# A change to a kernel

A Trainium2 kernel in raw Bass. Each change is traced through the code before it is run; then its result is given, and at the end why.

## The inputs

From the reference program:

~~~python
kernel_name = 'mk_adaln_d1_jaxref_r4_04c994'
~~~

The reference program's inputs, by name, type and shape:

~~~text
L0_attn_hidden_states: float32 [4, 512, 512]
L0_attn_Wq: float32 [512, 384]
L0_attn_Wk: float32 [512, 384]
L0_attn_Wv: float32 [512, 768]
L0_attn_Wa: float32 [512, 6]
L0_attn_Wb: float32 [512, 6]
L0_attn_Wg: float32 [512, 768]
L0_attn_Wo: float32 [768, 512]
L0_attn_conv_wq: float32 [384, 4]
L0_attn_conv_wk: float32 [384, 4]
L0_attn_conv_wv: float32 [768, 4]
L0_attn_A_log: float32 [6]
L0_attn_dt_bias: float32 [6]
L0_attn_norm_weight: float32 [128]
L0_ffn_w_gate: float32 [2048, 512]
L0_ffn_w_up: float32 [2048, 512]
L0_ffn_w_down: float32 [512, 2048]
L0_c: float32 [4, 512]
L0_wmod: float32 [512, 3072]
~~~

## The kernel

This version passes the check below. Parts that the changes do not touch are left out, as marked.

~~~python
import numpy as np
import concourse.bass as bass
from concourse import mybir
NB, SEQ, D, H, DK, DV, FF = 4, 512, 512, 6, 64, 128, 2048
NS = SEQ // 128
HEADS = [0, 2, 4, 1, 3, 5]
EPS = 1e-5
NT1 = 19
CONSTS = ["ident", "SG", "LE", "CH0", "CH1", "BO", "ON", "EP"]
def constants():
    i = np.arange(128)
    r, c = i[:, None], i[None, :]
    same = (r // 64) == (c // 64)
    m = {
        "ident": r == c,
        "SG": (r > c) & same,
        "LE": (r <= c) & same,
        "CH0": (r < 64) & (c >= 0),
        "CH1": (r >= 64) & (c >= 0),
        "BO": same,
        "ON": np.full((128, 128), 1.0 / 128),
        "EP": np.full((128, 128), EPS * DK),
# ... lines 23 to 31 left out
class Eng:
    def __init__(self, sem, serial=False):
        self.sem, self.n, self.q, self.seen, self.serial = sem, 0, [], {}, serial
    def wait(self, *toks):
        for t in toks:
            if t is None:
                continue
            if isinstance(t, (list, tuple)) and t and isinstance(t[0], (list, tuple)):
                self.wait(*t)
                continue
            if not t:
                continue
            sem, v = t
            if self.seen.get(id(sem), 0) < v:
                self.seen[id(sem)] = v
                self.q.append(lambda e, sem=sem, v=v: e.wait_ge(sem, v))
    def op(self, fn, *waits, inc=True):
        self.wait(*waits)
        if self.serial:
            self.wait((self.sem, self.n))
        if not inc:
            self.q.append(fn)
            return None
        self.n += 1
        self.q.append(lambda e: fn(e).then_inc(self.sem, 1))
        return (self.sem, self.n)
    def run(self, e):
        for f in self.q:
            f(e)
class Slot:
    def __init__(self, sem):
        self.sem, self.n = sem, 0
    def start(self, eng, out, in_, *waits):
        eng.wait(*waits)
        self.n += 16
        eng.q.append(lambda e: e.dma_start(out, in_).then_inc(self.sem, 16))
        return (self.sem, self.n)
class Ring:
    def __init__(self, n):
        self.n, self.i, self.free = n, -1, [[] for _ in range(n)]
    def take(self):
        self.i = (self.i + 1) % self.n
        return self.i, self.free[self.i]
def build(nc, x, W1, cw, dtb, alog, nw, Wo, cT, wmod, wg, cst, out):
    f32, f32r = mybir.dt.float32, mybir.dt.float32r
    ALU, ACT = mybir.AluOpType, mybir.ActivationFunctionType
    names = [0]
    def at(off, shape, dt=f32):
        names[0] += 1
        n = 4
        for s in shape[1:]:
            n *= s
        assert off % 32 == 0 and off + n <= 229216, (off, n)
        return nc.alloc_sbuf_tensor_at(f"t{names[0]}", shape, dt, offset=off)
    class Map:
        def __init__(self, base):
            self.p = base
        def new(self, shape, dt=f32):
            n = 4
            for s in shape[1:]:
                n *= s
            t = at(self.p, shape, dt)
            self.p += (n + 31) // 32 * 32
            return t
    scrU = nc.dram_tensor("scrU", (16, 128, 15, 128), f32).ap()
    scrA = nc.dram_tensor("scrA", (NS, 96, 32, 32), f32).ap()
    scrP = nc.dram_tensor("scrP", (NS, 96, 32, 32), f32).ap()
    scrX = nc.dram_tensor("scrX", (16, 128, D), f32).ap()
    M = Map(16384)
    NC_ = len(CONSTS) * 128
    cs = M.new([128, NC_ + 512 + 8])
    C = {n: cs[:, i * 128:(i + 1) * 128] for i, n in enumerate(CONSTS)}
# ... lines 104 to 112 left out
    EX = M.new([128, NS, 4, 24])
    GC = M.new([128, NS, 2, NB, 3])
# ... lines 115 to 117 left out
    P = M.new([128, NS, 24, 128])
    top = M.p
    A_ = Map(top)
# ... lines 121 to 125 left out
    Y = [A_.new([128, SEQ]) for _ in range(2)]
    O = [A_.new([128, SEQ]) for _ in range(3)]
    Am = A_.new([128, NS, 24, 32])
    GMT = A_.new([128, H, 128])
    EV = A_.new([128, H, 128])
    Ab = [A_.new([128, H, 128]) for _ in range(2)]
    p3 = top - 24 * 128 * 4
    nAps, Pps = [A_.new([96, 32, 32]), at(p3, [96, 32, 32])], [A_.new([96, 32, 32]), at(p3 + 4096, [96, 32, 32])]
    tmps = [A_.new([96, 256]), at(p3 + 8192, [96, 256])]
    assert A_.p <= 229216, A_.p
    p_off = top - NS * 24 * 128 * 4
    S_ = Map(p_off)
    wm = [S_.new([128, 4, 512]) for _ in range(2)]
    modn = S_.new([4, 6, 512])
    X = [S_.new([128, D]) for _ in range(3)]
    XN = [S_.new([128, D]) for _ in range(2)]
    HF = [S_.new([128, 4, 128]) for _ in range(2)]
# ... lines 143 to 145 left out
    w_off = a_after_h + 11 * 2048 + 24 * 512
    Wearly = [at(w_off + i * 2048, [128, 4, 128], f32r) for i in range(4)]
    WH, WL = Whi + Wearly[0:2], Wlo + Wearly[2:4]
    am_off = a_after_h + 11 * 2048
    ab = at(am_off, [12, NB * SEQ])
    zt = at(am_off + 8192, [128, 16, 12])
    z2 = at(am_off + 8192 + 768, [128, 16, H])
    z3 = at(am_off + 8192 + 768 + 384, [128, 16, H])
    B_ = Map(top)
    S = B_.new([128, NB * 3, 128])
    Sg = B_.new([128, 3, 128])
    U = [B_.new([128, 9, 128]) for _ in range(2)]
    UG = [B_.new([128, H, 128]) for _ in range(2)]
# ... lines 159 to 167 left out
    XB = [B_.new([128, D]) for _ in range(2)]
    YB = [B_.new([128, D]) for _ in range(2)]
    Woh = B_.new([128, H, D], f32r)
    wol_off = B_.p
    Wot = B_.new([128, H, D])
    Wol = at(wol_off, [128, H, D], f32r)
    gaB = B_.new([128, NB, D])
    assert B_.p <= 229216, B_.p
    c0 = Map(p_off - 3 * NB * SEQ * 4)
    SI = [c0.new([128, 512]) for _ in range(2)]
    gbB = c0.new([128, NB, D])
    XC = [c0.new([128, D]) for _ in range(2)]
    yacc2 = c0.new([128, 4, D])
    assert c0.p <= p_off
    c0 = Map(p_off)
    Graw = c0.new([128, 3, 512])
    Gb = [c0.new([128, 3, 512], f32r) for _ in range(3)]
    yacc = at(c0.p, [128, 12, D])
    assert c0.p + 12 * 2048 <= top
    c0 = Map(a_after_h)
    XNC = [c0.new([128, D]) for _ in range(2)]
    hfc_off = c0.p
    HFC = [c0.new([128, 4, 128]) for _ in range(2)]
    XC += [at(hfc_off + i * 2048, [128, D]) for i in range(2)]
    XF = [at(c0.p + i * 2048, [128, D]) for i in range(4)]
    FH = [c0.new([128, 512], f32r) for _ in range(4)]
    FL = [c0.new([128, 512], f32r) for _ in range(4)]
    GF = c0.new([128, 512])
    Gb += [c0.new([128, 3, 512], f32r) for _ in range(5)]
    assert c0.p <= 229216, c0.p
    Ghi, Glo = [Gb[0], Gb[2], Gb[4], Gb[6]], [Gb[1], Gb[3], Gb[5], Gb[7]]
    def ya(u):
        return yacc[:, u, :] if u < 12 else yacc2[:, u - 12, :]
    PSt = nc.alloc_psum_tensor("ps", [128, 8, 512], f32)
    def bank(i):
        return PSt[:, i, :]
    def pair(i):
        return PSt[:, 2 * i:2 * i + 2, 0:384].rearrange("p a (m t) -> p a m t", m=3)
    def heads(t):
        return t.rearrange("p (a m) t -> p a m t", a=2)
    nsem = [0]
    def sem():
        nsem[0] += 1
        return nc.alloc_semaphore(f"s{nsem[0]}")
    PE, V, SC, SY = (Eng(sem()) for _ in range(4))
    G = Eng(sem(), serial=True)
    def slots(n):
        return [Slot(sem()) for _ in range(n)]
    def bc(ap, axis, shape):
        return ap.unsqueeze(axis).broadcast_to(shape)
    def mm(o, l, r, start, stop, last=False, *waits):
        return PE.op(lambda e: e.matmul(o, l, r, start=start, stop=stop, skip_group_check=True), *waits, inc=last)
    def mm3(o, lh, ll, rh, rl, first, stop, last=False):
        mm(o, lh, rh, first, False)
        mm(o, ll, rh, False, False)
        return mm(o, lh, rl, False, stop, last)
    def tr(o, i, idn, last=False, *waits):
        return PE.op(lambda e: e.transpose(o, i, idn), *waits, inc=last)
    def act(o, i, f, *waits, **k):
        return SC.op(lambda e: e.activation(o, i, f, **k), *waits)
    def tt(E, o, a, b, op, *waits):
        return E.op(lambda e: e.tensor_tensor(o, a, b, op), *waits)
    def ts(E, o, a, s1, s2, o1, o2, *waits):
        if s2 is None:
            return E.op(lambda e: e.tensor_scalar(o, a, s1, None, o1), *waits)
        return E.op(lambda e: e.tensor_scalar(o, a, s1, s2, o1, o2), *waits)
    def stt(o, a, s, b, o1, o2, *waits):
        return V.op(lambda e: e.scalar_tensor_tensor(o, a, s, b, o1, o2), *waits)
    def cp(E, o, i, *waits):
        return E.op(lambda e: e.tensor_copy(o, i), *waits)
    SC.q.append(lambda e: e.preload_act_table_set("silu_and_others"))
    k_c, k_cw, k_nw, k_dt, k_al, k_cT, k_id = slots(7)
    x_slots = slots(3)
    x_ring = Ring(3)
    def load_x(u):
        s, b = u // 4, u % 4
        r, free = x_ring.take()
        return r, x_slots[r].start(SY, X[r][:, :], x[b, s * 128:(s + 1) * 128, :], free)
    order = [s * 4 + b for b in range(4) for s in range(4)]
    xl = [load_x(order[0]), load_x(order[1])]
    t_id = k_id.start(SY, cs[:, 0:128], cst[:, 0:128])
    t_ep = k_c.start(SY, cs[:, NC_ + 512:NC_ + 520], cst[:, NC_ + 512:NC_ + 520])
    t_cT = k_cT.start(SY, cTt[:, :, :], cT)
    wm_slots = slots(2)
    wm_ring = Ring(2)
    t_wm = []
    def load_mod(i):
        r, free = wm_ring.take()
        t_wm.append((r, wm_slots[r].start(SY, wm[r][:, :, :], wmod[:, :, i * 512:(i + 1) * 512], free)))
    load_mod(0)
    load_mod(1)
    t_cst = Slot(sem()).start(SY, cs[:, 128:NC_ + 512], cst[:, 128:NC_ + 512])
    xl.append(load_x(order[2]))
    t_cw = k_cw.start(SY, cwt[:, :, :], cw)
    t_nw = k_nw.start(SY, nwt[:, :], nw)
# ... lines 263 to 265 left out
    WSEQ = [0, 1, 2, 3] + [4 + n for n in tiles]
    w_slots = slots(2)
    w_ring = Ring(2)
    wh_ring = Ring(4)
    def load_w(j):
        r, free = w_ring.take()
        return r, w_slots[r].start(SY, Wraw[r][:, :, :], W1[WSEQ[j]], free)
# ... lines 273 to 277 left out
    def split_w(j, ld):
        r, t = ld
        h, free = wh_ring.take()
        a = act(WH[h][:, :, :], Wraw[r][:, :, :], ACT.Copy, t, free)
        b = tt(V, WL[h][:, :, :], Wraw[r][:, :, :], WH[h][:, :, :].bitcast(f32), ALU.subtract, a, free)
        w_ring.free[r] = [b]
        return h, b
    def mod_rows(i):
        r, t = t_wm[i]
        bk = 6 + i % 2
        PE.wait(t, t_silu, bfree[bk])
        for k in range(4):
            tk = mm(bank(bk)[0:4, :], cTt[:, k, :], wm[r][:, k, :], k == 0, k == 3, k == 3)
        wm_ring.free[r] = [tk]
# ... lines 292 to 296 left out
        return tm
    def mod_cols(i, dst, tm):
        PE.wait(tm, t_id, bfree[6])
        for k in range(4):
            tk = tr(bank(6)[:, k * 4:k * 4 + 4], modn[:, i, k * 128:(k + 1) * 128], ident[0:4, 0:4], k == 3)
        t = cp(V, modT[:, dst, :, :].rearrange("p k b -> p (k b)"), bank(6)[:, 0:16], tk)
        bfree[6] = [t]
        return t
# ... lines 305 to 307 left out
    def rstd(u, src, t_src):
        n = u % 2
        a = V.op(lambda e: e.bn_stats(st6[:, n, :], src), t_src, st_free[n])
        a = V.op(lambda e: e.bn_aggr(mv[:, u, :], st6[:, n, :]), a)
        st_free[n] = [a]
        l = act(rs[:, u:u + 1], mv[:, u, 1:2], ACT.Ln, a, bias=epsc)
        return act(rs[:, u:u + 1], rs[:, u:u + 1], ACT.Exp, l, scale=-0.5)
    def norms(us, src, stats, XNs, HFs, i_sh, i_sc, t_mod, ring, base, res):
        N, st = len(us), {}
        for n in range(N + 4):
            if n >= 4:
                u, o = us[n - 4], st[n - 4]
                c = (u % 4) * SEQ + (u // 4) * 128
                lo = tt(G, Hlo[:, :, c:c + 128], HFs[o["m"]][:, :, :], Hhi[:, :, c:c + 128].bitcast(f32),
                        ALU.subtract, o["hi"])
                hf_free[o["m"]] = [lo]
                res[u] = lo
            if n >= 3 and n - 3 < N:
                u, o = us[n - 3], st[n - 3]
                b, m = u % 4, n % 2
                c = b * SEQ + (u // 4) * 128
                hs = []
                for k in range(4):
                    i_, o_ = bank(o["bk"])[:, k * 128:(k + 1) * 128], HFs[m][:, k, :]
                    s1, s2 = modT[:, i_sc, k, b:b + 1], modT[:, i_sh, k, b:b + 1]
                    if n % 2:
                        hs.append(ts(V, o_, i_, s1, s2, ALU.mult, ALU.add, o["tk"], t_mod, hf_free[m]))
                    else:
                        hs.append(act(o_, i_, ACT.Identity, o["tk"], t_mod, hf_free[m], scale=s1, bias=s2))
                ring.free[o["r"]] = [hs[3]]
                o["hi"] = act(Hhi[:, :, c:c + 128], HFs[m][:, :, :], ACT.Copy, hs[3])
                o["m"] = m
            if n >= 2 and n - 2 < N:
                o = st[n - 2]
                m = n % 2
                o["r"], free = ring.take()
                o["bk"] = base + o["r"]
                PE.wait(o["xn"], free, t_id)
                for k in range(4):
                    tk = tr(bank(o["bk"])[:, k * 128:(k + 1) * 128], XNs[m][:, k * 128:(k + 1) * 128], ident, k == 3)
                xn_free[m] = [tk]
                o["tk"] = tk
            if n >= 1 and n - 1 < N:
                u, o = us[n - 1], st[n - 1]
                m = (n + 1) % 2
                o["xn"] = ts(V, XNs[m][:, :], o["x"], mv[:, u, 0:1], rs[:, u:u + 1], ALU.subtract, ALU.mult, o["l"],
                             xn_free[m])
                o["rd"].append(o["xn"])
            if n < N:
                xt, t, rd = src(n)
                st[n] = {"x": xt, "l": rstd(us[n], xt, [t, t_ep]) if stats else t, "rd": rd}
            yield
    wl = [load_w(0), load_w(1)]
    def src_x(n):
        r, t = xl[n]
        rd = []
        x_ring.free[r] = rd
        return X[r][:, :], t, rd
    t_hn = {}
    n_ring = Ring(2)
    t_m = []
    def norm_x():
        for n, _ in enumerate(norms(order, src_x, True, XN, HF, 0, 1, t_m, n_ring, 4, t_hn)):
            if 3 <= n + 2 < 16:
                xl.append(load_x(order[n + 2]))
            yield
    nrm = norm_x()
    next(nrm)
    next(nrm)
    m0, m1 = mod_rows(0), mod_rows(1)
    t_m += [mod_cols(0, 0, m0), mod_cols(1, 1, m1)]
    for _ in range(6):
        next(nrm)
    load_mod(2)
    load_mod(3)
    def late_mods(early):
        tms = early + [mod_rows(4), mod_rows(5)]
        t_sb, t_cb = mod_cols(3, 2, tms[1]), mod_cols(4, 3, tms[2])
        for n, i in ((0, 2), (1, 5)):
            src = modn[:, i, :]
            a = stt(gnat[:, n, :], src, -1.0, src, ALU.mult, ALU.max, tms[i - 2])
            a = ts(V, gnat[:, n, :], gnat[:, n, :], 0.25, None, ALU.max, None, a)
            c_ = ts(V, sgn[:, n, :], src, 0.0, 2.0, ALU.is_ge, ALU.mult, a)
            c_ = ts(V, sgn[:, n, :], sgn[:, n, :], -1.0, None, ALU.add, None, c_)
            t = tt(V, gnat[:, n, :], gnat[:, n, :], sgn[:, n, :], ALU.mult, c_)
        return t_sb, t_cb, t
    pr = Ring(4)
    def project(h, tw, b):
        i, free = pr.take()
        PE.wait(free, tw, t_hn[12 + b])
        c = slice(b * SEQ, (b + 1) * SEQ)
        for k in range(4):
            t = mm3(bank(i), WH[h][:, k, :], WL[h][:, k, :], Hhi[:, k, c], Hlo[:, k, c], k == 0, k == 3, k == 3)
        return i, t
    y_ring, o_ring = Ring(2), Ring(3)
    o_slots = slots(3)
    def conv(i, t, j, dst=None, between=lambda: None):
        y, free = y_ring.take() if dst is None else (None, [])
        p, yy = bank(i), Y[y] if dst is None else dst
        w = lambda n: cwt[:, j, n:n + 1]
        a = act(yy[:, :], p, ACT.Copy, t, free, t_cw, scale=w(3))
        for n in (2, 1, 0):
            d = 3 - n
            a = stt(yy[:, d:SEQ], p[:, 0:SEQ - d], w(n), yy[:, d:SEQ], ALU.mult, ALU.add, a)
            between()
        pr.free[i] = [a]
        return y, a
    t_scrU = {}
    def store_unit(o, t, tile, b):
        dst = scrU.rearrange("(s b) p j t -> b j p s t", b=4)[b, tile]
        src = O[o][:, :].rearrange("p (s t) -> p s t", s=4)
        tk = o_slots[o].start(SY, dst, src, t)
        o_ring.free[o] = [tk]
        t_scrU[(tile, b)] = tk
    def next_w(j):
        got_w = split_w(j, wl[j])
        if j + 2 < NT1:
            wl.append(load_w(j + 2))
        return got_w
    hw = [next_w(j) for j in range(4)]
    t_k = {}
    for b in range(4):
        for m in range(4):
            h, tw = hw[m]
            i, t = project(h, tw, b)
            if m == 0:
                t_ab = cp(V, ab[:, b * SEQ:(b + 1) * SEQ], bank(i)[0:12, :], t)
                pr.free[i] = [t_ab]
            else:
                _, t_k[(m - 1, b)] = conv(i, t, m - 1, kT[:, m - 1, b * SEQ:(b + 1) * SEQ])
            next(nrm, None)
        if b == 1:
            early = [mod_rows(2), mod_rows(3)]
            load_mod(4)
            load_mod(5)
    wh_ring = Ring(2)
    wh_ring.free = [[t], [t]]
    SQ = [at(w_off, [128, 3, SEQ]), at(w_off + 6144, [128, 3, SEQ])]
    sq_free = [[t], [t]]
    SC.q.append(lambda e: e.preload_act_table_set("silu_and_others"))
    PE.wait(t_ab, t_id, t_cst, bfree[7])
    for u in range(16):
        s, b = u // 4, u % 4
        tk = tr(bank(7)[:, u * 12:u * 12 + 12], ab[:, b * SEQ + s * 128:b * SEQ + s * 128 + 128],
                ident[0:12, 0:12], u == 15)
    t_z = cp(V, zt[:, :, :].rearrange("p u c -> p (u c)"), bank(7)[:, 0:192], tk)
    bfree[7] = [t_z]
    SC.q.append(lambda e: e.preload_act_table_set("natural_log_exp_and_others"))
    sh = [128, 16, H]
    t_a = tt(V, zt[:, :, 0:6], zt[:, :, 0:6], bc(dtbt[:, :], 1, sh), ALU.add, t_z, t_dt)
    a = act(z2[:, :, :], zt[:, :, 0:6], ACT.Abs, t_a)
    a = act(z2[:, :, :], z2[:, :, :], ACT.Exp, a, scale=-1.0)
    a = act(z2[:, :, :], z2[:, :, :], ACT.Ln, a, bias=onec)
    a = stt(z3[:, :, :], zt[:, :, 0:6], 0.0, z2[:, :, :], ALU.max, ALU.add, a)
    t_g = tt(V, g[:, :, :], z3[:, :, :], bc(nexpA[:, :], 1, sh), ALU.mult, a, t_nexp)
    a = act(z2[:, :, :], zt[:, :, 6:12], ACT.Exp, a, scale=-1.0)
    a = ts(V, z2[:, :, :], z2[:, :, :], 1.0, None, ALU.add, None, a)
    t_be = V.op(lambda e: e.reciprocal(beta[:, :, :], z2[:, :, :]), a)
    t_nb = ts(V, nbeta[:, :, :], beta[:, :, :], -1.0, None, ALU.mult, None, t_be)
    t_kb, t_sq = {}, {}
    mods = {}
    setup_done = [list(t_hn.values()), xn_free, hf_free]
    def k_square(b):
        kk = kT[:, :, b * SEQ:(b + 1) * SEQ]
        a = act(kk, kk, ACT.Silu, [t_k[(m, b)] for m in range(3)])
        t_sq[b] = tt(G, SQ[b % 2][:, :, :], kk, kk, ALU.mult, a, sq_free[b % 2])
    def k_norm():
        k_square(0)
        yield
        for b in range(4):
            y = SQ[b % 2]
            kk = kT[:, :, b * SEQ:(b + 1) * SEQ]
            PE.wait(t_sq[b], t_cst, pairs.free)
            for m in range(3):
                t = mm(bank(4 + m), C["BO"], y[:, m, :], True, True, m == 2)
            SC.q.append(lambda e: e.preload_act_table_set("natural_log_exp_and_others"))
            a = act(y[:, :, :], PSt[:, 4:7, :], ACT.Ln, t)
            pairs.free = [[a], [a]]
            a = act(y[:, :, :], y[:, :, :], ACT.Exp, a, scale=-0.5)
            SC.q.append(lambda e: e.preload_act_table_set("silu_and_others"))
            t_kb[b] = tt(V, kk, kk, y[:, :, :], ALU.mult, a)
            sq_free[b % 2] = [t_kb[b]]
            if b < 3:
                k_square(b + 1)
            if b == 1:
                bfree[:] = [[a]] * 8
                mods["sb"], mods["cb"], mods["gn"] = late_mods(early)
                setup_done.append(list(mods.values()))
                pairs.free = [pairs.free[0], [a] + bfree[6] + bfree[7]]
            yield
    pairs = Ring(2)
    pairs.free = [[bfree[4], bfree[5], n_ring.free], [bfree[6], bfree[7]]]
    def pfree(i, t):
        pairs.free[i] = [t]
    ab_ring = Ring(2)
    a_slots = [slots(4), slots(4)]
    for q in (0, 64):
        t_am0 = G.op(lambda e, q=q: e.memset(Am[q:q + 32, :, :, :], 0.0), t_g, t_nb, t_z)
    t_am = {}
# ... lines 507 to 509 left out
    def decay_mult(u, GMx, free_gm):
        return tt(V, GMx[:, :, :], bc(C["SG"], 1, [128, H, 128]), bc(g[:, u, :], 2, [128, H, 128]), ALU.mult,
                  t_g, t_cst, free_gm)
    def decay_exp(a, GMx, Ex, free_e):
        p, free = pairs.take()
        PE.wait(a, free)
        for par in range(2):
            t = mm(PSt[:, 4 + 2 * p + par, 0:384], C["LE"], GMx[:, 3 * par:3 * par + 3, :], True, True, par == 1)
        e = act(heads(Ex), pair(2 + p), ACT.Exp, t, free_e)
        pfree(p, e)
        return t, e
    def sums(s):
        p, free = pairs.take()
        bk = bank(4 + 2 * p)
        rhs = g[:, 4 * s:4 * s + 4, :].rearrange("p u h -> p (u h)")
        PE.wait(free, t_g, t_cst)
        for n, w in enumerate(("LE", "SG", "CH0", "CH1")):
            t = mm(bk[:, n * 24:n * 24 + 24], C[w], rhs, n == 0, True, n == 3)
        e = act(EX[:, s, :, :].rearrange("p n h -> p (n h)"), bk[:, 0:96], ACT.Exp, t)
        pfree(p, e)
        v = EX[:, s, :, :].rearrange("p n (b a m) -> p n b a m", b=4, a=2)
        for par in range(2):
            q = slice(64 * par, 64 * par + 64)
            for c in range(2):
                a = cp(V, GC[q, s, c, :, :], v[q, 2 + c, :, par, :], e)
        w = tt(V, nbg[:, 4 * s:4 * s + 4, :].rearrange("p u h -> p (u h)"),
               nbeta[:, 4 * s:4 * s + 4, :].rearrange("p u h -> p (u h)"), EX[:, s, 0, :], ALU.mult, e, t_nb)
        t_ex[s] = w
    def inverse_1(s):
        nonlocal gm_free, ev_free
        e_free = setup_done if s < 3 else pp_free[1]
        if s == 0:
            gm_free, ev_free = [t_kb[3], t_kb[2]], [t_kb[3], t_kb[2]]
            ab_ring.free = [gm_free, gm_free]
        gf = [gm_free, ev_free, ab_ring.free[0], ab_ring.free[1]]
        gm = [decay_mult(s * 4 + b, gms[b], gf[b]) for b in range(4)]
        yield
        SC.q.append(lambda e: e.preload_act_table_set("natural_log_exp_and_others"))
        E = []
# ... lines 549 to 552 left out
        ab_ring.free = [[t], [t]]
        sums(s)
        SC.q.append(lambda e: e.preload_act_table_set("silu_and_others"))
        yield
        toks, am = [], []
        for b in range(4):
            u = s * 4 + b
            p, free = pairs.take()
            PE.wait(free, t_kb[b])
            for m in range(3):
                for par in range(2):
                    r = slice(64 * par, 64 * par + 64)
                    kk = kT[r, m, b * SEQ + s * 128:b * SEQ + s * 128 + 128]
                    t = mm(PSt[:, 4 + 2 * p + par, m * 128:m * 128 + 128], kk, kk, True, True, m == 2 and par == 1)
            i, free = ab_ring.take()
            ev = a = tt(V, heads(Ab[i][:, :, :]), pair(2 + p), heads(P[:, s, b * 6:b * 6 + 6, :]), ALU.mult, t, E[b],
                        free)
            pfree(p, a)
            a = tt(G, Ab[i][:, :, :], Ab[i][:, :, :], bc(nbeta[:, u, :], 2, [128, H, 128]), ALU.mult, a, t_nb)
            for c in range(2):
                q = slice(64 * c + 32, 64 * c + 64)
                t = cp(G, Am[q, s, b * 6:b * 6 + 6, :], Ab[i][q, :, 64 * c:64 * c + 32], a, t_am0)
            am.append(t)
            d = []
# ... lines 577 to 580 left out
            ab_ring.free[i] = [am[-1]] + d
            toks += d
            if b == 3:
                a_out[s], t_am[s] = toks, am
                t_pz[s] = G.op(lambda e: e.memset(P[:, s, :, :], 0.0), ev)
            yield
    nap_slots, pp_slots = slots(2), slots(2)
    pin_slots = slots(4)
    pp_free = [[], setup_done]
    def inverse_2(s, E, x):
        nAp, Pp, tmp = nAps[x], Pps[x], tmps[x]
        t = nap_slots[x].start(SY, nAp[:, :, :], scrA[s], a_out[s], pp_free[x])
        a = G.op(lambda e: e.memset(Pp[:, :, :], 0.0), pp_free[x])
        dg = Pp[:, :, :].rearrange("p a b -> p (a b)")[:, 0:1024:33]
        a = G.op(lambda e: e.memset(dg, 1.0), a)
        yield
        E.wait(t)
        for j in range(31):
            n, w = j + 1, 31 - j
            tm = tmp[:, 0:n * w].rearrange("p (c t) -> p c t", c=n)
            a = tt(E, tm, Pp[:, 0:n, j:j + 1].broadcast_to([96, n, w]),
                   bc(nAp[:, j + 1:32, j], 1, [96, n, w]), ALU.mult, a)
            yield
            a = tt(E, Pp[:, 0:n, j + 1:32], Pp[:, 0:n, j + 1:32], tm, ALU.add, a)
            yield
        o = pp_slots[x].start(SY, scrP[s], Pp[:, :, :], a)
        pp_free[x] = [a, o]
        din[s] = []
        for k in range(4):
            q = slice(32 * k, 32 * k + 32)
            din[s].append(pin_slots[k].start(SY, P[q, s, :, q],
                                             scrP[s, k * 24:k * 24 + 24].rearrange("h c t -> c h t"), o, t_pz[s]))
    def merge(s):
# ... lines 614 to 616 left out
        for b in range(5):
            if b:
                hb = slice(b * 6 - 6, b * 6)
                p, free = pairs.take()
                PE.wait(free, v, tT)
                for h_ in range(6):
# ... lines 623 to 625 left out
                for c in range(2):
                    q, w = slice(64 * c, 64 * c + 32), slice(64 * c + 32, 64 * c + 64)
                    src = PSt[q, 4 + 2 * p:6 + 2 * p, 0:192].rearrange("p a (m c t) -> p a m c t", m=3, c=2)[:, :, :, c, :]
                    a = cp(V, heads(P[:, s, hb, :])[q, :, :, w], src, t2, tT)
                pfree(p, a)
                t_P[(s, b - 1)] = a
            if b < 4:
                hb = slice(b * 6, b * 6 + 6)
                tT = V.op(lambda e, hb=hb: e.transpose(GMT[:, :, :], P[:, s, hb, :]), din[s], t_pz[s], gm_free)
                p, free = pairs.take()
                PE.wait(free, din[s], t_pz[s], t_am[s][b])
                for c in range(2):
# ... lines 638 to 645 left out
                pfree(p, v)
            yield
    lanes = [[(0, 1, k_norm()), (5, 1, inverse_1(0)), (11, 1, inverse_1(1)), (17, 1, inverse_1(2)), (26, 1, merge(0)),
              (35, 1, inverse_1(3)), (41, 1, merge(1)), (46, 1, merge(2)), (55, 1, merge(3))],
# ... lines 650 to 653 left out
    def begin(slot):
        for l, lane in enumerate(lanes):
            if running[l] is None and lane and lane[0][0] <= slot:
                running[l] = lane.pop(0)
            left[l] = running[l][1] if running[l] else 0
    def side(l, n=99):
        while running[l] and left[l] and n:
            left[l] -= 1
            n -= 1
            if next(running[l][2], "end") == "end":
                running[l] = None
                if lanes[l] and lanes[l][0][0] <= slot:
                    running[l] = lanes[l].pop(0)
                    left[l] += 1
    slot = 0
    SC.q.append(lambda e: e.preload_act_table_set("silu_and_others"))
    nxt = next_w(4)
    for n, tile in enumerate(tiles):
        h, tw = nxt
        for b in range(4):
            if b == 1 and n < 14:
                nxt = next_w(5 + n)
            begin(slot)
            i, t = project(h, tw, b)
            o, free = o_ring.take()
            if tile >= 9:
                a = act(O[o][:, :], bank(i), ACT.Silu, t, free)
                pr.free[i] = [a]
            else:
                y, a = conv(i, t, 3 + tile, between=lambda: side(1, 1))
                a = act(O[o][:, :], Y[y][:, :], ACT.Silu, a, free)
                y_ring.free[y] = [a]
            store_unit(o, a, tile, b)
            if b == 3:
                wh_ring.free[h] = [t]
            side(0)
            side(1)
            side(2)
            slot += 1
    while any(running) or any(lanes):
        begin(99)
        for l in range(3):
            side(l)
    t_sb, t_cb, t_gn = mods["sb"], mods["cb"], mods["gn"]
    SC.q.append(lambda e: e.preload_act_table_set("natural_log_exp_and_others"))
    allA = [(E_.sem, E_.n) for E_ in (PE, V, SC, G)] + [o_ring.free]
    stores = [t_scrU[k] for k in t_scrU]
    u_slots, u_ring, g_slots, g_ring = slots(2), Ring(2), slots(2), Ring(2)
    xb_slots, xb_ring = slots(2), Ring(2)
    ul, gl, xbl, got = {}, {}, {}, {}
    def load_u(u):
        r, free = u_ring.take()
        ul[u] = (r, u_slots[r].start(SY, U[r][:, :, :], scrU[u, :, 0:9], allA, stores, free))
    def load_g(u):
        r, free = g_ring.take()
        gl[u] = (r, g_slots[r].start(SY, UG[r][:, :, :], scrU[u, :, 9:15], allA, stores, free))
    def load_xb(u):
        s, b = u // 4, u % 4
        r, free = xb_ring.take()
        xbl[u] = (r, xb_slots[r].start(SY, XB[r][:, :], x[b, s * 128:(s + 1) * 128, :], allA, free))
    load_u(0)
    load_g(0)
    load_u(1)
    t_wo = slots(1)[0].start(SY, Wot[:, :, :], Wo, allA)
    load_g(1)
    load_xb(0)
    load_xb(1)
    for E_ in (PE, V, SC, G):
        E_.wait(allA)
    t_s0 = G.op(lambda e: e.memset(S[:, :, :], 0.0))
    t_d0 = G.op(lambda e: e.memset(dl[:, :, :], 0.0))
    def gate_rows(n, dst):
        for b in range(NB):
            p, free = pairs.take()
            bk = bank(4 + 2 * p)
            t = mm(bk, sel[:, b * 128:(b + 1) * 128], gnat[:, n, :], True, True, True, free, t_gn)
            a = act(dst[:, b, :], bk, ACT.Copy, t)
            pfree(p, a)
        return a
    def setup_b():
        o["t_ga"] = gate_rows(0, gaB)
        yield
        a = act(Wot[:, :, :], Wot[:, :, :], ACT.Copy, t_wo, t_nw, scale=nwt[:, 0:1])
        a = act(Woh[:, :, :], Wot[:, :, :], ACT.Copy, a)
        o["t_wo"] = tt(G, Wol[:, :, :], Wot[:, :, :], Woh[:, :, :].bitcast(f32), ALU.subtract, a)
        yield
    o = {}
    st = {k: [] for k in ("gmb", "eb", "kbg", "qg", "pan", "sg", "d", "o", "o2", "r", "ot", "oz", "ozs")}
    r2 = {n: Ring(2) for n in ("Kd", "Vb", "QgT", "WT", "PAT")}
    r2["Q2"] = Ring(3)
    t_S = {b: t_s0 for b in range(NB)}
    def prep(u):
# ... lines 746 to 749 left out
        ex = lambda n: EX[:, s, n, b * 6:b * 6 + 6]
        q3 = lambda bk: bk[:, 0:384].rearrange("p (m a t) -> p m a t", m=3, a=2)
        o = {}
        gm = decay_mult(u, GMb, st["gmb"])
        p, free = pairs.take()
        PE.wait(free, t_u)
        for m in range(3):
# ... lines 757 to 759 left out
        n_, free = r2["Kd"].take()
        o["Kd"] = n_
        t_kbg = tt(V, Kbg[:, :, :, :], q3(bank(4 + 2 * p)), sc_(nbg[:, u, :]), ALU.mult, t, t_ex[s], st["kbg"])
        o["t_kd"] = tt(V, Kd[n_][:, :, :, :], q3(bank(4 + 2 * p)), sc_(ex(1)), ALU.mult, free)
        t_qg = tt(V, Qg[:, :, :, :], q3(bank(5 + 2 * p)), sc_(ex(0)), ALU.mult, st["qg"])
        pfree(p, t_qg)
        n_, free = r2["Q2"].take()
        o["Q2"] = n_
        o["t_q2"] = tt(G, Q2[n_][:, :, :], U[r][:, 0:3, :], U[r][:, 0:3, :], ALU.mult, t_u, free)
        yield
        gm, e = decay_exp(gm, GMb, Eb[:, :, :], st["eb"])
        st["gmb"] = [gm]
        yield
        p, free = pairs.take()
        PE.wait(free)
        for h_ in range(6):
            t = tr(PSt[:, 4 + 2 * p + h_ // 3, (h_ % 3) * 128:(h_ % 3) * 128 + 128], U[r][:, 3 + h_, :], ident, h_ == 5)
        n_, free = r2["Vb"].take()
        o["Vb"] = n_
        o["t_vb"] = tt(V, heads(Vb[n_][:, :, :]), pair(2 + p),
                       bc(beta[:, u, :].rearrange("p (a m) -> p a m", a=2), 3, [128, 2, 3, 128]), ALU.mult, t, free)
        pfree(p, o["t_vb"])
        yield
        p, free = pairs.take()
        PE.wait(free)
        for m in range(3):
            for par in range(2):
                q = slice(64 * par, 64 * par + 64)
                t = mm(PSt[:, 4 + 2 * p + par, m * 128:m * 128 + 128], U[r][q, m, :], kT[q, m, col], True, True,
                       m == 2 and par == 1)
        u_ring.free[r] = [t, o["t_q2"]]
        if u + 2 < 16:
            load_u(u + 2)
        a_s = tt(V, heads(PAn[:, :, :]), pair(2 + p), heads(Eb[:, :, :]), ALU.mult, t, e, st["pan"])
        pfree(p, a_s)
        st["eb"] = [a_s]
        yield
        p, free = pairs.take()
        PE.wait(free, t_qg, t_kbg, t_P[(s, b)])
        for m in range(3):
# ... lines 800 to 805 left out
        n_, free = r2["QgT"].take()
        o["QgT"] = n_
        act(QgT[n_][:, :, :].rearrange("p m t -> p (m t)"), bank(4 + 2 * p)[:, 0:384], ACT.Copy, t, free)
        n_, free = r2["WT"].take()
# ... lines 810 to 813 left out
        p, free = pairs.take()
# ... lines 815 to 818 left out
        n_, free = r2["PAT"].take()
# ... lines 820 to 886 left out
        g_ring.free[gr] = [o["t_og"]]
# ... lines 888 to 891 left out
    t_x1 = {}
    def post(u):
        s, b = u // 4, u % 4
        r = got[u]
        p, free = pairs.take()
        PE.wait(free, r["t_o2"], r["t_q2"])
        for par in range(2):
            mm(PSt[:, 4 + 2 * p + par, 0:384], C["ON"], O2[:, 3 * par:3 * par + 3, :], True, False)
        for par in range(2):
            w = slice(64 * par, 64 * par + 64)
            t = mm(PSt[:, 4 + 2 * p + par, 0:384], C["EP"][w, :], Q2[r["Q2"]][w, :, :], False, True, par == 1)
        st["o2"] = [t]
        r2["Q2"].free[r["Q2"]] = [t]
        a = act(ho(R), PSt[:, 4 + 2 * p:6 + 2 * p, 0:384], ACT.Ln, t, st["r"])
        pfree(p, a)
        a = act(R[:, :, :], R[:, :, :], ACT.Exp, a, scale=-0.5)
        yield
        a = tt(V, OZ[:, :, :], OT[:, :, :], R[:, :, :], ALU.mult, a, r["t_og"], st["oz"])
        st["ot"] = [a]
        st["r"] = [a]
        hi = act(OZh[:, :, :], OZ[:, :, :], ACT.Copy, a, st["ozs"])
        yield
        lo = tt(V, OZl[:, :, :], OZ[:, :, :], OZh[:, :, :].bitcast(f32), ALU.subtract, hi, st["ozs"])
        st["oz"] = [lo]
        yield
        p, free = pairs.take()
        PE.wait(free, lo, o["t_wo"])
        for h_ in range(6):
            t = mm3(bank(4 + 2 * p), OZh[:, h_, :], OZl[:, h_, :], Woh[:, h_, :], Wol[:, h_, :], h_ == 0, h_ == 5,
                    h_ == 5)
        st["ozs"] = [t]
        xr, t_x = xbl[u]
        k, free = x1_ring.take()
        a = tt(V, YB[k][:, :], bank(4 + 2 * p), gaB[:, b, :], ALU.mult, t, o["t_ga"], free)
        pfree(p, a)
        a = tt(G, YB[k][:, :], YB[k][:, :], XB[xr][:, :], ALU.add, a, t_x)
        xb_ring.free[xr] = [a]
        yield
        t_r = rstd(u, YB[k][:, :], [a])
        t_x1[u] = x1_slots[k].start(SY, scrX[u], YB[k][:, :], a)
        x1_ring.free[k] = [t_x1[u], t_r]
        if u + 2 < 16:
            load_xb(u + 2)
        yield
    graw_slot = slots(1)[0]
    graw_free = []
    gw = Ring(4)
    def split_ff(r, t):
        nonlocal graw_free
        a = act(Ghi[r][:, :, :], Graw[:, :, :], ACT.Copy, t, gw.free[r])
        b_ = tt(V, Glo[r][:, :, :], Graw[:, :, :], Ghi[r][:, :, :].bitcast(f32), ALU.subtract, a, gw.free[r])
        graw_free = [b_]
        return b_
    def load_ff(j):
        t = graw_slot.start(SY, Graw[:, :, :], wg[j], graw_free)
        r, free = gw.take()
        return r, split_ff(r, t)
    fw = {}
    def weave(*gens):
        gens = [g_ for g_ in gens if g_ is not None]
        while gens:
            for g_ in list(gens):
                if next(g_, "end") == "end":
                    gens.remove(g_)
    weave(prep(0), setup_b())
    for u in range(17):
        weave(rec(u) if u < 16 else None, prep(u + 1) if u < 15 else None, post(u - 1) if u else None)
        if u == 8:
            p_read = (PE.sem, PE.n)
            t_graw = graw_slot.start(SY, Graw[:, :, :], wg[0], p_read)
        if u == 10:
            fw[0] = (gw.take()[0], split_ff(0, t_graw))
            fw[1] = (gw.take()[0], graw_slot.start(SY, Graw[:, :, :], wg[1], graw_free))
    allB = [(E_.sem, E_.n) for E_ in (PE, V, SC, G)] + [x1_ring.free, xb_ring.free, u_ring.free]
    for E_ in (PE, V, SC, G, SY):
        E_.wait(allB)
    SC.q.append(lambda e: e.preload_act_table_set("silu_and_others"))
    hf_free[:] = [[], []]
    xn_free[:] = [[], []]
    pairs.free = [[], []]
    xf_slots, xc_slots, xc_ring = slots(4), slots(4), Ring(4)
    def load_xc(u, *w):
        r, free = xc_ring.take()
        return r, xc_slots[r].start(SY, XC[r][:, :], scrX[u], t_x1[u], free, *w)
    xf = [xf_slots[s].start(SY, XF[s][:, :], scrX[s * 4], t_x1[s * 4]) for s in range(4)]
    xl = {}
    t_hc = {}
    f_first = []
    def src_c(n):
        rd = []
        if n < 4:
            f_first.append(rd)
            return XF[n][:, :], xf[n], rd
        r, t = xl[n]
        xc_ring.free[r] = rd
        return XC[r][:, :], t, rd
    def norm_c():
        xc_ring.n = 2
        for n, _ in enumerate(norms(order, src_c, False, XNC, HFC, 2, 3, [t_sb, t_cb], Ring(1), 7, t_hc)):
            if 4 <= n + 1 < 16:
                xl[n + 1] = load_xc(order[n + 1])
            yield
    nrm = norm_c()
    for _ in range(8):
        next(nrm)
    t_gb = gate_rows(1, gbB)
    fw[1] = (1, split_ff(1, fw[1][1]))
    gub = Ring(4)
    yb = Ring(3)
    yb.free = [[pairs.free[0]], [], [pairs.free[1]]]
    si_ring, f_ring = Ring(2), Ring(4)
    f_ring.free = [list(r_) for r_ in f_first]
    gf_free = []
    t_y = {}
    outs = []
    xo = {}
    NG = 8
    def gate_up(q, b, step):
        nonlocal gf_free
        c = slice(b * SEQ, (b + 1) * SEQ)
        fs = []
        for jj in range(2):
            w, tw = fw[2 * q + jj]
            i1, free1 = gub.take()
            i2, free2 = gub.take()
            PE.wait(free1, free2, tw, t_hc[12 + b])
            for n, i in ((0, i1), (1, i2)):
                for k in range(4):
# ... lines 1020 to 1022 left out
                if n == 0:
                    z, free = si_ring.take()
                    t_si = act(SI[z][:, :], bank(i), ACT.Silu, t, free)
                    gub.free[i] = [t_si]
            a = tt(V, GF[:, :], bank(i2), SI[z][:, :], ALU.mult, t, t_si, gf_free)
            gub.free[i2] = [a]
            si_ring.free[z] = [a]
            k, free = f_ring.take()
            hi = act(FH[k][:, :], GF[:, :], ACT.Copy, a, free)
            lo = tt(V, FL[k][:, :], GF[:, :], FH[k][:, :].bitcast(f32), ALU.subtract, hi, free)
            gf_free = [lo]
            fs.append((k, w, lo))
            step()
        return fs
    def down(q, b, fs, step):
        for s in range(4):
            u = s * 4 + b
            i, free = yb.take()
            PE.wait(free, fs[0][2], fs[1][2])
            for n, (k, w, _) in enumerate(fs):
                tk = slice(s * 128, (s + 1) * 128)
                t = mm3(bank(4 + i), FH[k][:, tk], FL[k][:, tk], Ghi[w][:, 2, :], Glo[w][:, 2, :], n == 0, n == 1,
                        n == 1)
            if q == 0:
                t_y[u] = cp(V, ya(u), bank(4 + i), t)
            else:
                t_y[u] = tt(V, ya(u), bank(4 + i), ya(u), ALU.add, t, t_y[u])
            yb.free[i] = [t_y[u]]
            if q == NG - 1:
                r, t_x = xo[u]
                a = tt(G, ya(u), ya(u), gbB[:, b, :], ALU.mult, t_y[u], t_gb)
                a = tt(G, ya(u), ya(u), XC[r][:, :], ALU.add, a, t_x)
                xc_ring.free[r] = [a]
                outs.append(Slot(sem()).start(SY, out[b, s * 128:(s + 1) * 128, :], ya(u), a))
            step()
        for k, w, _ in fs:
            f_ring.free[k] = [t]
        if b == 3:
            for k, w, _ in fs:
                gw.free[w] = [t]
    pend = None
    for q in range(NG):
        for b in range(4):
            if q == 0 and b:
                while 12 + b not in t_hc:
                    next(nrm)
            fs = gate_up(q, b, (lambda: (next(nrm, None), next(nrm, None))) if (q, b) == (0, 0) else (lambda: None))
            if pend is not None:
                down(*pend, (lambda: next(nrm, None)) if q == 0 else (lambda: None))
            pend = (q, b, fs)
            if q == NG - 1:
                for s in range(4):
                    xo[s * 4 + b] = load_xc(s * 4 + b)
            if b == 1 and q + 1 < NG:
                for j in (2 * q + 2, 2 * q + 3):
                    fw[j] = load_ff(j)
            if q == 0 and b == 3:
                for _ in nrm:
                    pass
                yb.n, yb.i = 4, 2
                yb.free.append([t_hc[15]])
                xc_ring.n, xc_ring.free = 4, xc_ring.free[0:2] + [[t_hc[15]], [t_hc[15]]]
    down(*pend, lambda: None)
    SY.wait(outs)
    with nc.Block() as block:
        @block.sync
        def _(e):
            SY.run(e)
        @block.tensor
        def _(e):
            PE.run(e)
        @block.vector
        def _(e):
            V.run(e)
        @block.scalar
        def _(e):
            SC.run(e)
        @block.gpsimd
        def _(e):
            G.run(e)
def tiles(w, n):
    return np.ascontiguousarray(w.reshape(4, 128, n, 128).transpose(2, 1, 0, 3))
def kernel(**inputs):
# ... lines 1106 to 1108 left out
    A = lambda n: v["L0_attn_" + n]
# ... lines 1110 to 1133 left out
    arrays = {k: np.ascontiguousarray(a) for k, a in arrays.items()}
    nc = bacc.Bacc("TRN2", target_bir_lowering=False, num_devices=1)
    h = {k: nc.dram_tensor("in_" + k, a.shape, mybir.dt.from_np(a.dtype), kind="ExternalInput").ap()
         for k, a in arrays.items()}
    out = nc.dram_tensor("out", (NB, SEQ, D), mybir.dt.float32, kind="ExternalOutput").ap()
# ... lines 1139 to 1143 left out
~~~

## The check

Each version is built for the chip and then run in the instruction-level simulator with its race detector on. The run must end, and the outputs must be finite and agree with the reference within bounds. A version can fail by a data race, a semaphore race, a deadlock, NaN or inf, wrong values, a read of memory that it has not written, or a refusal by the build. The simulator fills memory that was never written with NaN and refuses most reads of bytes that still belong to an earlier tile.

## Change 1, to the kernel above

~~~diff
--- before.py
+++ after.py
@@ -189,13 +189,13 @@
     hfc_off = c0.p
     HFC = [c0.new([128, 4, 128]) for _ in range(2)]
     XC += [at(hfc_off + i * 2048, [128, D]) for i in range(2)]
-    XF = [at(c0.p + i * 2048, [128, D]) for i in range(4)]
     FH = [c0.new([128, 512], f32r) for _ in range(4)]
     FL = [c0.new([128, 512], f32r) for _ in range(4)]
     GF = c0.new([128, 512])
     Gb += [c0.new([128, 3, 512], f32r) for _ in range(5)]
     assert c0.p <= 229216, c0.p
     Ghi, Glo = [Gb[0], Gb[2], Gb[4], Gb[6]], [Gb[1], Gb[3], Gb[5], Gb[7]]
+    XF = [yacc[:, i, :] for i in range(4)]
     def ya(u):
         return yacc[:, u, :] if u < 12 else yacc2[:, u - 12, :]
     PSt = nc.alloc_psum_tensor("ps", [128, 8, 512], f32)
@@ -426,10 +426,14 @@
         return got_w
     hw = [next_w(j) for j in range(4)]
     t_k = {}
+    ahead = [project(*hw[0], 0)]
     for b in range(4):
         for m in range(4):
-            h, tw = hw[m]
-            i, t = project(h, tw, b)
+            if (b, m) != (3, 3):
+                while 12 + b + (m == 3) not in t_hn:
+                    next(nrm)
+                ahead.append(project(*hw[(m + 1) % 4], b + (m == 3)))
+            i, t = ahead.pop(0)
             if m == 0:
                 t_ab = cp(V, ab[:, b * SEQ:(b + 1) * SEQ], bank(i)[0:12, :], t)
                 pr.free[i] = [t_ab]
@@ -445,6 +449,7 @@
     SQ = [at(w_off, [128, 3, SEQ]), at(w_off + 6144, [128, 3, SEQ])]
     sq_free = [[t], [t]]
     SC.q.append(lambda e: e.preload_act_table_set("silu_and_others"))
+    nxt = next_w(4)
     PE.wait(t_ab, t_id, t_cst, bfree[7])
     for u in range(16):
         s, b = u // 4, u % 4
@@ -477,6 +482,8 @@
         for b in range(4):
             y = SQ[b % 2]
             kk = kT[:, :, b * SEQ:(b + 1) * SEQ]
+            if b < 3:
+                k_square(b + 1)
             PE.wait(t_sq[b], t_cst, pairs.free)
             for m in range(3):
                 t = mm(bank(4 + m), C["BO"], y[:, m, :], True, True, m == 2)
@@ -487,8 +494,6 @@
             SC.q.append(lambda e: e.preload_act_table_set("silu_and_others"))
             t_kb[b] = tt(V, kk, kk, y[:, :, :], ALU.mult, a)
             sq_free[b % 2] = [t_kb[b]]
-            if b < 3:
-                k_square(b + 1)
             if b == 1:
                 bfree[:] = [[a]] * 8
                 mods["sb"], mods["cb"], mods["gn"] = late_mods(early)
@@ -593,7 +598,8 @@
         a = G.op(lambda e: e.memset(Pp[:, :, :], 0.0), pp_free[x])
         dg = Pp[:, :, :].rearrange("p a b -> p (a b)")[:, 0:1024:33]
         a = G.op(lambda e: e.memset(dg, 1.0), a)
-        yield
+        for _ in range(7):
+            yield
         E.wait(t)
         for j in range(31):
             n, w = j + 1, 31 - j
@@ -667,14 +673,22 @@
                     left[l] += 1
     slot = 0
     SC.q.append(lambda e: e.preload_act_table_set("silu_and_others"))
-    nxt = next_w(4)
+    ahead = [project(*nxt, 0)]
     for n, tile in enumerate(tiles):
-        h, tw = nxt
         for b in range(4):
-            if b == 1 and n < 14:
-                nxt = next_w(5 + n)
             begin(slot)
-            i, t = project(h, tw, b)
+            h = nxt[0]
+            if b == 0 and n < 14:
+                nxt_ = next_w(5 + n)
+            if b < 3:
+                ahead.append(project(*nxt, b + 1))
+                if b == 2:
+                    wh_ring.free[h] = [ahead[-1][1]]
+                    if n < 14:
+                        nxt = nxt_
+            elif n < 14:
+                ahead.append(project(*nxt, 0))
+            i, t = ahead.pop(0)
             o, free = o_ring.take()
             if tile >= 9:
                 a = act(O[o][:, :], bank(i), ACT.Silu, t, free)
@@ -684,8 +698,6 @@
                 a = act(O[o][:, :], Y[y][:, :], ACT.Silu, a, free)
                 y_ring.free[y] = [a]
             store_unit(o, a, tile, b)
-            if b == 3:
-                wh_ring.free[h] = [t]
             side(0)
             side(1)
             side(2)
@@ -722,10 +734,10 @@
         E_.wait(allA)
     t_s0 = G.op(lambda e: e.memset(S[:, :, :], 0.0))
     t_d0 = G.op(lambda e: e.memset(dl[:, :, :], 0.0))
-    def gate_rows(n, dst):
+    def gate_rows(n, dst, step=2):
         for b in range(NB):
             p, free = pairs.take()
-            bk = bank(4 + 2 * p)
+            bk = bank(4 + step * p)
             t = mm(bk, sel[:, b * 128:(b + 1) * 128], gnat[:, n, :], True, True, True, free, t_gn)
             a = act(dst[:, b, :], bk, ACT.Copy, t)
             pfree(p, a)
@@ -959,6 +971,10 @@
         if u == 8:
             p_read = (PE.sem, PE.n)
             t_graw = graw_slot.start(SY, Graw[:, :, :], wg[0], p_read)
+        if u == 14:
+            p_read = (PE.sem, PE.n)
+            xf_slots = slots(4)
+            xf = [xf_slots[s].start(SY, XF[s], scrX[s * 4], t_x1[s * 4], p_read) for s in range(4)]
         if u == 10:
             fw[0] = (gw.take()[0], split_ff(0, t_graw))
             fw[1] = (gw.take()[0], graw_slot.start(SY, Graw[:, :, :], wg[1], graw_free))
@@ -969,11 +985,10 @@
     hf_free[:] = [[], []]
     xn_free[:] = [[], []]
     pairs.free = [[], []]
-    xf_slots, xc_slots, xc_ring = slots(4), slots(4), Ring(4)
+    xc_slots, xc_ring = slots(4), Ring(4)
     def load_xc(u, *w):
         r, free = xc_ring.take()
         return r, xc_slots[r].start(SY, XC[r][:, :], scrX[u], t_x1[u], free, *w)
-    xf = [xf_slots[s].start(SY, XF[s][:, :], scrX[s * 4], t_x1[s * 4]) for s in range(4)]
     xl = {}
     t_hc = {}
     f_first = []
@@ -981,26 +996,25 @@
         rd = []
         if n < 4:
             f_first.append(rd)
-            return XF[n][:, :], xf[n], rd
+            return XF[n], xf[n], rd
         r, t = xl[n]
         xc_ring.free[r] = rd
         return XC[r][:, :], t, rd
     def norm_c():
         xc_ring.n = 2
-        for n, _ in enumerate(norms(order, src_c, False, XNC, HFC, 2, 3, [t_sb, t_cb], Ring(1), 7, t_hc)):
+        for n, _ in enumerate(norms(order, src_c, False, XNC, HFC, 2, 3, [t_sb, t_cb], Ring(2), 6, t_hc)):
             if 4 <= n + 1 < 16:
                 xl[n + 1] = load_xc(order[n + 1])
             yield
     nrm = norm_c()
     for _ in range(8):
         next(nrm)
-    t_gb = gate_rows(1, gbB)
+    t_gb = gate_rows(1, gbB, 1)
     fw[1] = (1, split_ff(1, fw[1][1]))
     gub = Ring(4)
-    yb = Ring(3)
-    yb.free = [[pairs.free[0]], [], [pairs.free[1]]]
+    yb = Ring(2)
+    yb.free = [[pairs.free[0]], [pairs.free[1]]]
     si_ring, f_ring = Ring(2), Ring(4)
-    f_ring.free = [list(r_) for r_ in f_first]
     gf_free = []
     t_y = {}
     outs = []
@@ -1044,14 +1058,14 @@
                 t = mm3(bank(4 + i), FH[k][:, tk], FL[k][:, tk], Ghi[w][:, 2, :], Glo[w][:, 2, :], n == 0, n == 1,
                         n == 1)
             if q == 0:
-                t_y[u] = cp(V, ya(u), bank(4 + i), t)
+                t_y[u] = cp(V, ya(u), bank(4 + i), t, f_first)
             else:
                 t_y[u] = tt(V, ya(u), bank(4 + i), ya(u), ALU.add, t, t_y[u])
             yb.free[i] = [t_y[u]]
             if q == NG - 1:
                 r, t_x = xo[u]
-                a = tt(G, ya(u), ya(u), gbB[:, b, :], ALU.mult, t_y[u], t_gb)
-                a = tt(G, ya(u), ya(u), XC[r][:, :], ALU.add, a, t_x)
+                a = tt(V, ya(u), ya(u), gbB[:, b, :], ALU.mult, t_y[u], t_gb)
+                a = tt(V if u == 15 else G, ya(u), ya(u), XC[r][:, :], ALU.add, a, t_x)
                 xc_ring.free[r] = [a]
                 outs.append(Slot(sem()).start(SY, out[b, s * 128:(s + 1) * 128, :], ya(u), a))
             step()
@@ -1079,8 +1093,8 @@
             if q == 0 and b == 3:
                 for _ in nrm:
                     pass
-                yb.n, yb.i = 4, 2
-                yb.free.append([t_hc[15]])
+                yb.n, yb.i = 4, 1
+                yb.free += [[t_hc[15]], [t_hc[15]]]
                 xc_ring.n, xc_ring.free = 4, xc_ring.free[0:2] + [[t_hc[15]], [t_hc[15]]]
     down(*pend, lambda: None)
     SY.wait(outs)
~~~

### Trace

1. The hunks in order.
 - XF moves from c0 scratch to `yacc[:, 0..3, :]`.
 - The first projection loop runs one project ahead, pumping `nrm`.
 - `nxt = next_w(4)` moves ahead of the ab transposes.
 - `k_square(b + 1)` moves before the norm of b.
 - inverse_2 yields 7 times before `E.wait(t)`.
 - The main tile loop runs one project ahead; `wh_ring.free` is set at b == 2.
 - gate_rows gains `step`.
 - The XF loads are issued at u == 14, waiting on `p_read`.
 - norm_c uses Ring(2) at banks 6 and 7; gate_rows(1) uses banks 4 and 5; yb has two banks, then four.
 - f_ring loses its initial waits; the q == 0 copies wait on f_first.
 - The final gate multiply moves to V.

2. XF address. Graw and Gb[0..2] start at p_off: Graw 6144 bytes, three Gb of 6144, so yacc starts at p_off + 24576. Rows 0..3 span p_off + 24576 to p_off + 32768. P holds NS*24*128*4 = 49152 bytes from p_off to top, so XF lies inside P: 24576/12288 = slot s = 2, first 8192 of its 12288 bytes. Who reads P for s = 2? In phase B, `PE.wait(free, t_qg, t_kbg, t_P[(s, b)])` guards reads of P[:, s] by PE in prep(u), u = 8..11. Other users of the region (p3 buffers at top - 12288) are s = 3, disjoint.

3. Are those reads finished when the load starts? The load at u == 14 comes after weave(rec(14), prep(15), post(13)). `p_read = (PE.sem, PE.n)` covers every PE increment up to then. prep(11) was queued at weave u = 10. The matmuls on PE complete in program order, as the Trainium skill's TensorE page states, so that count covers the P reads. If another engine than PE read P in phase B, the lines are partly left out, but the passing wg[0] load into Graw (P s = 0) at u == 8 uses the same sort of wait; P is bf-free fp32 and the use printed is on PE. The V writer of P (merge) and the G writer (the memset in inverse_1) preceded allA, and DMA writers din precede merge through its waits. SY waited allA through load_u's waits.

4. Data of XF: scrX[s*4] for s = 0..3 means u = 0, 4, 8, 12. t_x1[12] is set in post(12), woven at u == 13, before the u == 14 block. `t_x1[s * 4]` exists for all four. Good. Readers: norms with stats False take `t = xf[n]` as "l", and XN op waits `o["l"]`. mv and rs come from rstd in post, ordered by allB. The first writer of the XF region later is ya(0..3) with q == 0: u = s*4+b; u = 0..3 are ya rows 0..3. `cp(..., t, f_first)`: f_first is a list of lists of tokens. Eng.wait: t = f_first is a list whose t[0] is a list → recursion on each rd; rd is a list of tuples → t[0] is a tuple → recursion. All four rds hold their xn token by then? src is called for n = 0..3 in the first four nexts, xn for n = 3 in the fifth; eight nexts ran, so all filled. V reads them and V writes, after those tokens. Closed.

5. Does anything else write yacc 0..3 between u = 14 and the end of phase B? Gb[0..2] and Graw sit below p_off + 24576. Gb[3..] live in c0 from a_after_h, past the former XF. Removing XF does not shift FH, since XF was at c0.p without advancing it. FH and FL overlaid the old XF, hence the dropped f_ring waits. HFC and XC[2], XC[3] are unaffected. FH first writes wait GF only, after allB on SC. That closes.

6. First loop look-ahead. pr = Ring(4), banks 0..3. ahead starts with bank 0 before any consumer. At (0,0): project m = 1 into bank 1, then pop bank 0. At (0,3): project bank 0 needs pr.free[0], set at (0,0): held. `t_hn[12 + b]`: initial `project(*hw[0], 0)` needs t_hn[12]. order is s fastest with b outermost: order[3] = 12. res[u] is set at n >= 4 for us[n-4], so us[3] at n = 7, the eighth next. Before: 2 + 6 = 8 nexts. So t_hn[12] is present.
 For b+1 = 1, u = 13 is order[7], n = 11, the twelfth next. After (0,0..2) three nexts have run, making 11; the while loop supplies one more. `12 + b + (m == 3)` at other m is already present. At (3,2), 12+3 only; (3,3) appends nothing. Sixteen projects, sixteen pops.

7. Does the older code's t after the loop change? `sq_free = [[t], [t]]` and `wh_ring.free = [[t], [t]]` use t from the last pop, the last project's token: (3,3) pops the sixteenth. The mod_rows at b == 1 use banks 6, 7: norm ring uses 4, 5. Same.
 The queue order on V and SC: pumped `next(nrm)` precedes consumers; project waits PE on t_hn from G, needing V/SC ops already queued. An x load: norm_x's `xl.append` is in the wrapper after the step; each next with `3 <= n + 2 < 16` issues one. No circular wait: PE project (b+1,0) waits t_hn, whose producers wait transposes queued earlier on PE. Fine.

8. `nxt = next_w(4)` moved before the `t_z` section. wh_ring = Ring(2) with free [[t],[t]] just above; WH[0], WL[0] reused after all projections. wl[4] exists as next_w(2) appended load 4. SC's split waits t, then ab transposes follow on PE; no cycle. load_w(6) waits the split's b. SQ at w_off overlays Wearly, not Whi[0]/Wlo[0]; WH[0:2] are Whi. The first-token guard holds.

9. k_norm with k_square(b+1) before the norm of b. SQ[(b+1)%2] waits sq_free[(b+1)%2]. At b = 1: k_square(2) uses SQ[0], sq_free[0] = t_kb[0], set at b = 0: V wrote kk after reading y. At b = 2: k_square(3), SQ[1], t_kb[1]. At b = 0: k_square(1), SQ[1] with t. kk for b+1 is disjoint from b. The activation set: Silu queued under silu set, preloaded before; at b >= 1, the previous iteration ended with the silu preload. PE reads of SQ[x] precede act Ln on the same y; closed.

10. Main loop. wh_ring after next_w(4): i = 0. n = 0, b = 0: `nxt_ = next_w(5)` takes slot 1, free [t]. Project ahead (tile 0, b 1). Is `h = nxt[0]` right? nxt is (0, tw) until b == 2, where ahead project is b 3, the last use of h = 0; free[0] set to that token; then nxt = slot 1. b == 3: project(slot 1, 0). n = 1, b = 0: next_w(6) takes slot 0, with the free token of project(·,3). Right. At n = 14, nothing new; nxt stays; b = 0..2 append 1..3, b = 3 appends none; 60 pops.
 pr.free: one ahead; at unit k, project k+1 into bank (k+1)%4, freed at unit k-3. Held. `ahead = [project(*nxt, 0)]` occurs before lanes; fine.

11. Does an interleave deadlock arise from inverse_2's later yields? Seven yields only delay emission; dependants are generated lazily: merge(s) uses `din[s]`, set at inverse_2's end. Each inverse_2 now takes six more yields. If a lane's start slot and rate let merge(0) at slot 26 run before din[0] exists, python raises KeyError or uses missing data. The lanes 1 and 2 are left out (650 to 653), so their rates and slots are unseen. Units take 62 yields plus 7; a rate change is modest, and `while any(running)` finishes. This stays unproved; side(1, 1) calls within conv consume the same budget. If tuned by the passing author, six steps cost at most a few slots.

12. norm_c on banks 6, 7 with ring 2; gate_rows(1, step 1) uses banks 4, 5: pairs p in 0, 1. Banks 6, 7 written first after allB. yb two banks 4, 5, freed by the gate activations' tokens. Later yb.n = 4, i = 1, free gets two entries for banks 6, 7 with t_hc[15]. t_hc[15] is the lo op for the last unit, us[15] = 15: follows Hhi which follows hs[3], the last read of its bank; the other bank's reads by unit 14 precede? Unit 14's alternate-parity reads run on V or SC. lo(15) on G is serial after lo(14), which waited on hi(14), after hs[3] of 14. Both banks closed. `yb.i = 1` sends the next take to 2. If q == 0 ended with i at another value, 16 or fewer takes: next is bank 6, valid; later takes 4, 5 use their free. down for (0,3) is pending until q = 1, fine.

13. k order of gate_up and norms: project of q = 0 uses `t_hc[12 + b]`; eight nexts give t_hc[12]. xl[n+1] loads from n >= 3, unchanged. XC ring n = 2 initially: XC[0], XC[1]. Unchanged.

14. Last gate: V multiplies ya(u) by gbB after t_y, waiting t_gb; G adds for u < 15 waiting a; u == 15 on V. V has no serial flag, but `a` is waited. t_x is waited. All SBUF operands, same partitions.

15. Forecast: the riskiest access is the XF load into P's slot s = 2 while phase B runs; `p_read` and the u == 14 placement close it. The open point is the unseen lane timing of step 11. A pass is expected.

Verdict before the run: it passes the check (chance of passing: 80 in 100).

### Result

The version passed the check.

## Why change 1 passed

A near version failed with a data race:

~~~text
PsumBankConflict: PSUM bank conflict (core 0): DVE READ(ps) and the earlier PE WRITE(ps) both use PSUM bank 5, partitions 0-31, and nothing orders them: the earlier instruction is PE instruction #1483 and engine DVE is only synchronized with PE instructions through #1482.
Prior Instruction I-2503 :  PE Matmult out=[dt.float32@ps_set+2560:[[4096, 128], [1, 512]]] in=[dt.float32@t7_55_set:[[1024, 4], [1, 512]], dt.float32@t1_49_set+1024:[[1544, 4], [1, 128]]] start_tensor_calc=True stop_tensor_calc=True tile_size=(32, 128) tile_position=(0, 0)  update:S[s1]++1
[cut]
~~~

From that version to this one:

~~~diff
--- before.py
+++ after.py
@@ -735,8 +735,8 @@
     t_s0 = G.op(lambda e: e.memset(S[:, :, :], 0.0))
     t_d0 = G.op(lambda e: e.memset(dl[:, :, :], 0.0))
-    def gate_rows(n, dst):
+    def gate_rows(n, dst, step=2):
         for b in range(NB):
             p, free = pairs.take()
-            bk = bank(4 + p)
+            bk = bank(4 + step * p)
             t = mm(bk, sel[:, b * 128:(b + 1) * 128], gnat[:, n, :], True, True, True, free, t_gn)
             a = act(dst[:, b, :], bk, ACT.Copy, t)
@@ -1010,5 +1010,5 @@
     for _ in range(8):
         next(nrm)
-    t_gb = gate_rows(1, gbB)
+    t_gb = gate_rows(1, gbB, 1)
     fw[1] = (1, split_ff(1, fw[1][1]))
     gub = Ring(4)
~~~

The easiest place to break is `gate_rows`, which serves two phases and now needs different banks in each. A `pairs` slot p owns banks 4 + 2p and 5 + 2p, as `pair(2 + p)` and prep's `bank(4 + 2 * p)` and `bank(5 + 2 * p)` show. In `setup_b`, woven with `prep(0)`, the bank must belong to the slot whose `free` token was awaited; the default `step=2` gives banks 4 and 6.

The near version used `bank(4 + p)`. Its message shows a matmul at +2560, which is 5 × 512, so bank 5, with the first `sel` block and `gnat` at n = 0. That is b = 0 of `gate_rows(0, gaB)` with p = 1. The awaited token covers banks 6 and 7, while bank 5 belonged to slot 0. The DVE read is likely `t_qg` of `prep(0)`, reading `bank(5 + 2 * p)`; the message does not name it.

The second call needs banks 4 and 5, since `norm_c` now works in 6 and 7. `gate_rows(1, gbB, 1)` supplies them, after `allB` and the reset of `pairs.free`.

The deciding rule, one token for both banks of a slot, comes from the code. The message and the Trainium skill's PSUM page agree that two engines need ordering on a bank.

On a chip. No chip run of this version is shown, and a pass in the simulator leaves that open.

The trace in hindsight. The forecast was right. Steps 2 to 4 (XF in P) and 12 (banks) carried it, but step 12 tested only the second `gate_rows` call. The first call, where the near version failed, was never traced.

Step 5 is false in "FH and FL overlaid the old XF": old XF was 4 × 2048 = 8192 bytes at `c0.p`, and FH is 4 × 2048 = 8192 bytes there, so only FH was overlaid. Step 2 also names only the p3 buffers as other users of the region: `modn` (p_off + 16384 to p_off + 28672) and `X[0]`, `X[1]` (up to p_off + 32768) share bytes with the new XF, which does no harm because their uses precede `allA`.

Step 11 rested on left-out lanes and a guess about tuning; the pass settles that `din[s]` exists when `merge(s)` needs it. Step 3 leaned on partly left-out `prep`; the pass settles the XF load under the checker.

To carry over. When a helper that takes slots from a shared PSUM ring gets a new bank formula, check for every caller that every other user of that bank is ordered in that phase, by the free token it waits for or, as after `allB`, by an earlier wait.
